# A change to a kernel

A Trainium2 kernel in raw Bass. Each change is traced through the code before it is run; then its result is given, and at the end why.

## The inputs

From the reference program:

~~~python
kernel_name = 'mk_adaln_ffn_d1_seqx_r4_5cbd36'
~~~

The reference program's inputs, by name, type and shape:

~~~text
x: float32 [32, 256, 256]
cond_2048: float32 [32, 512]
L0_cond_q_weight: float32 [256, 256]
L0_cond_k_weight: float32 [256, 256]
L0_cond_v_weight: float32 [256, 256]
L0_cond_w_weight: float32 [256, 256]
L0_cond_u_weight: float32 [256, 256]
L0_ffn_Wr: float32 [256, 8]
L0_ffn_W1: float32 [8, 256, 1024]
L0_ffn_W3: float32 [8, 256, 1024]
L0_ffn_W2: float32 [8, 1024, 256]
~~~

## The kernel

This version passes the check below. Parts that the changes do not touch are left out, as marked.

~~~python
from contextlib import ExitStack
import concourse.bass as bass
from concourse import mybir
ALU = mybir.AluOpType
ACT = mybir.ActivationFunctionType
AX = mybir.AxisListType
F32 = mybir.dt.float32
F32R = mybir.dt.float32r
BF16 = mybir.dt.bfloat16
I32 = mybir.dt.int32
U32 = mybir.dt.uint32
P = 128
B, S, D = 32, 256, 256
H, HD = 16, 16
NE, F, TOPK = 8, 1024, 2
T = B * S
CAP = -(-T * TOPK * 5 // (4 * NE))
C = D // P
# ... lines 19 to 21 left out
NBLK = CAP // BLK
# ... lines 23 to 53 stand in the diff
    def __init__(self, first, step=0, i=None):
        self.first, self.step, self.i = first, step, i
# ... lines 56 to 62 left out
    def value(self):
        return max(self.first, 0) if self.i is None else self.i * self.step + self.first
# ... lines 65 to 73 stand in the diff
    with ExitStack() as ctx:
# ... lines 75 to 77 left out
        def sb_attention(name, shape, dt=F32):
            return phase.enter_context(nc.sbuf_tensor(name, shape, dt))
        def pb(name):
            return ctx.enter_context(nc.psum_tensor(name, [P, 512], F32))
        def sem(name):
# ... lines 83 to 89 stand in the diff
        before = sb("before", [P, P], BF16)
# ... lines 91 to 102 left out
        wT = [sb_attention(f"wT{n}", [P, C, D]) for n in range(5)]
# ... lines 104 to 107 left out
        dcoef = [sb_attention(f"dcoef{n}", [P, C, B]) for n in range(5)]
# ... lines 109 to 114 left out
        rstd = sb_attention("rstd", [P, C])
# ... lines 116 to 123 stand in the diff
        vaug = [sb_attention(f"vaug{p}", [P, C, H, VW]) for p in (0, 1)]
        qst = [sb_attention(f"qst{p}", [P, H, S], BF16) for p in (0, 1)]
        kst = [sb_attention(f"kst{p}", [P, H, S], BF16) for p in (0, 1)]
        mx = sb_attention("mx", [P, C, H])
        nm = sb_attention("nm", [H, 3, S], BF16)
        nrest = sb_attention("nrest", [H, S])
        probs = [sb_attention(f"probs{n}", [P, C, S]) for n in range(8)]
# ... lines 131 to 133 left out
        on = sb_attention("on", [P, C, D])
        oT = sb_attention("oT", [P, C, S])
# ... lines 136 to 138 left out
        lg = sb_attention("lg", [P, C, NE])
# ... lines 140 to 167 left out
        banks = [pb(f"bank{n}") for n in range(8)]
        gen = banks[0:2]
        sc_ps = banks[2:4]
        st_ps = banks[4:6]
        o_ps = banks[6:8]
        gen3 = [g[:, :].rearrange("p (c n) -> p c n", c=C) for g in gen]
        filled = [sem(f"bank{n}_filled") for n in (0, 1)]
        drained = [sem(f"bank{n}_drained") for n in (0, 1)]
        w_in = sem("w_in")
# ... lines 177 to 182 stand in the diff
        numbers_ready = sem("numbers_ready")
# ... lines 184 to 194 left out
        q1_ready = sem("q1_ready")
        k1_ready = sem("k1_ready")
        q2_ready = sem("q2_ready")
# ... lines 198 to 205 stand in the diff
        n2_ready = sem("n2_ready")
        n3_ready = sem("n3_ready")
        nm_in = sem("nm_in")
        t_filled = sem("t_filled")
        p_ready = sem("p_ready")
        av_done = sem("av_done")
# ... lines 212 to 251 left out
        WQ, WK, WV, WW, WU = range(5)
        block = ctx.enter_context(nc.Block())
        def at(i, j):
# ... lines 255 to 257 left out
        def pieces_at(i, j):
            if j % NBLK not in (1, 2, 3) or (isinstance(i, int) and j >= NBLK):
                return None, ()
            p, n = j // NBLK, 2 * (j % NBLK - 1)
# ... lines 262 to 276 stand in the diff
            for n, w in enumerate(weights):
                sp.dma_start(wload[n][:, :, :], w.rearrange("(c p) i -> p c i", p=P)).then_inc(w_in, 16)
            sp.dma_start(cond_sb[:, :], cond).then_inc(small_in, 16)
# ... lines 280 to 315 stand in the diff
            def load_expert(e):
                for n, src in enumerate((w1, w3)):
                    sp.dma_start(w_raw[:, n, :].rearrange("p (c f) -> p c f", c=C),
                                 src[bass.ds(e.value, 1), :, :].rearrange("e (c p) f -> p (e c) f", p=P))\
                        .then_inc(w_raw_in, 16)
                sp.dma_start(w_raw[:, 2, :].rearrange("p (c d) -> p c d", c=FC),
                             w2[bass.ds(e.value, 1), :, :].rearrange("e (c p) d -> p (e c) d", p=P))\
                    .then_inc(w_raw_in, 16)
# ... lines 324 to 348 stand in the diff
            sp.wait_ge(adds_out, NE * NBLK * JT * 16)
            sp.wait_ge(y_out, B * 16)
        @block.gpsimd
        def _(pool):
# ... lines 353 to 355 left out
            pool.affine_select(out=ident[:, :], in_=ident[:, :], compare_op=ALU.not_equal, fill=1.0, base=0,
                               pattern=[[-1, P]], channel_multiplier=1).then_inc(const_ready, 1)
# ... lines 358 to 360 left out
            pool.memset(minus_half[:, :], -0.5).then_inc(const_ready, 1)
            pool.iota(expert_no_i[:, :], pattern=[[1, NE]], base=0, channel_multiplier=0).then_inc(const_ready, 1)
            pool.iota(token_no[:, :], pattern=[[P, C]], base=0, channel_multiplier=1).then_inc(const_ready, 1)
# ... lines 364 to 366 left out
            pool.memset(empty[:, :, 0], T).then_inc(const_ready, 1)
            pool.memset(empty[:, :, 1], 0).then_inc(const_ready, 1)
# ... lines 369 to 375 stand in the diff
                pool.wait_ge(set_drained, n + 7)
                pool.tensor_tensor(dcoef[n][:, :, :], dcoef[n][:, :, :],
                                   minus_half[:, :].rearrange("p (c b) -> p c b", c=C), ALU.pow)\
                    .then_inc(roots_ready, 1)
            def scale_x(t, p):
                pool.wait_ge(x_in[p], (t * 16 + (32 - 16 * p)).value)
                pool.wait_ge(xn_ready, t.value)
                pool.tensor_tensor(xs[:, :, :], x_tok[p][:, :, :],
                                   s1_all[p][:, :].unsqueeze(1).to_broadcast([P, C, D]), ALU.mult)\
                    .then_inc(xs_ready, 1)
            def inverse_root(t):
                pool.wait_ge(var_ready, (t + 1).value)
# ... lines 388 to 405 stand in the diff
                        pool.indirect_dma_start(
                            out=slots, out_offset=bass.IndirectOffsetOnAxis(ap=slot_i[:, c, k:k + 1], axis=0),
                            in_=entry[:, c, k, :], in_offset=None, bounds_check=NE * CAP - 1, oob_is_err=False)\
                            .then_inc(entries_out, 16)
            def pro():
                for t, p in ((Count(0), 0), (Count(1), 1)):
# ... lines 412 to 429 stand in the diff
                        out=xe[b][:, j, :], out_offset=None, in_=y_rows,
                        in_offset=bass.IndirectOffsetOnAxis(ap=tab[b][:, j, 0:1].bitcast(U32), axis=0),
# ... lines 432 to 438 stand in the diff
                    pool.indirect_dma_start(
                        out=out_rows, out_offset=bass.IndirectOffsetOnAxis(ap=tab[b][:, j, 0:1].bitcast(U32), axis=0),
                        in_=ye[:, j, :], in_offset=None, bounds_check=T - 1, oob_is_err=False,
                        compute_op=ALU.add).then_inc(adds_out, 16)
            def last():
                pool.wait_ge(entries_out, B * C * TOPK * 16)
                pool.wait_ge(y_out, B * 16)
# ... lines 446 to 448 left out
                def blocks(i, more):
                    for j in range(2 * NBLK):
                        if more or j < 2 * NBLK - 1:
# ... lines 452 to 458 stand in the diff
                blocks(NE // 2 - 1, False)
            slots_of(pool, pro, slot, last)
        @block.scalar
        def _(act):
            act.wait_ge(d_ready, 3)
            def ev_xT(t, p):
                b = BANK["xT"]
                act.wait_ge(filled[b], uses("xT", t).value)
                act.activation(xT[:, :, :], gen3[b], ACT.Copy).then_inc(drained[b], 1)
            def first_part(t, p, use, n, parts, first):
# ... lines 469 to 479 stand in the diff
                for c in range(C):
# ... lines 481 to 493 stand in the diff
                    .then_inc(o_drained, 1)
            def ev_oT(t, p):
                b = BANK["oT"]
                act.wait_ge(filled[b], uses("oT", t).value)
                act.activation(oT[:, :, :], gen3[b], ACT.Copy).then_inc(drained[b], 1)
            def ev_u(t, p):
                b = BANK["u"]
                act.wait_ge(filled[b], uses("u", t).value)
                for c in range(C):
                    ins = act.activation(skipT[:, c, :], gen3[b][:, c, :], ACT.Copy,
                                         scale=dcoef[WU][:, c, bass.ds(t.value, 1)])
                ins.then_inc(drained[b], 1)
            def ev_y(t, p):
                b = BANK["y"]
                act.wait_ge(y_out, (t * 16).value)
                act.wait_ge(filled[b], uses("y", t).value)
                act.activation(y_tok[:, :, :], gen3[b], ACT.Copy).then_inc(drained[b], 1)
            def ex_gap(t, p):
                act.wait_ge(gap_ready, (t + 1).value)
                act.wait_ge(pr_ready, t.value)
                act.activation(ex[:, :], gap[:, :], ACT.Exp).then_inc(ex_ready, 1)
# ... lines 515 to 523 stand in the diff
                act.wait_ge(w_raw_in, (e * 48 + 48).value)
                act.activation(piece(w_hi[p], n), piece(w_raw, n), ACT.Copy).then_inc(w_hi_ready, 1)
            def take_high(nb):
                act.wait_ge(up_filled, (nb * FC).value)
                for c in range(C):
                    act.wait_ge(xeT_filled, (nb * C + (c + 1)).value)
                    act.activation(xeT_hi[:, c, :], gen[c][:, :], ACT.Copy).then_inc(xeT_hi_ready, 1)
# ... lines 531 to 558 stand in the diff
                    nb = at(i, j)
                    for f in range(FC):
                        act.wait_ge(up_filled, (nb * FC + (f + 1)).value)
                        act.activation(sg[f % 2][:, :], banks[2 + f % 2][:, :], ACT.Silu).then_inc(sg_ready, 1)
# ... lines 563 to 582 left out
            slots_of(act, pro, slot, last)
# ... lines 584 to 591 stand in the diff
            dve.wait_ge(numbers_ready, 2)
            dve.tensor_scalar(expert_base[:, :], expert_no[:, :], float(CAP), None, ALU.mult).then_inc(d_ready, 1)
            dve.wait_ge(set_filled, 1)
            dve.tensor_copy(condT[:, :, :], banks[2][:, 0:4 * B].rearrange("p (c b) -> p c b", c=4))\
                .then_inc(set_drained, 1)
            dve.wait_ge(set_drained, 1)
# ... lines 598 to 605 stand in the diff
                dve.wait_ge(set_filled, n + 7)
                ps = banks[2 + n % 2][:, 0:C * B].rearrange("p (c b) -> p c b", c=C)
                dve.tensor_scalar(dcoef[n][:, :, :], ps, 1e-8, None, ALU.add).then_inc(set_drained, 1)
            dve.wait_ge(roots_ready, 5)
            dve.tensor_scalar(dcoef[WQ][:, :, :], dcoef[WQ][:, :, :], HD ** -0.5, None, ALU.mult).then_inc(d_ready, 1)
# ... lines 611 to 613 left out
            def norm(t, p):
                dve.wait_ge(xs_ready, (t + 1).value)
                for c in range(C):
# ... lines 617 to 623 stand in the diff
                ins.then_inc(aggr_ready, 1)
# ... lines 625 to 631 left out
            def rest(t, p, use, n, parts, rst, first, third):
                b = BANK[use]
                dve.wait_ge(first, (t + 1).value)
# ... lines 635 to 641 stand in the diff
                b = BANK["v"]
                dve.wait_ge(av_done, ((t - 1) * 4).value)
                dve.wait_ge(filled[b], uses("v", t).value)
# ... lines 645 to 655 stand in the diff
                dve.wait_ge(nm_in, (t * 48).value)
                dve.wait_ge(filled[b], uses("maxT", t).value)
                dve.tensor_scalar(nm[:, 0, :], ps, -1.0, None, ALU.mult).then_inc(n1_ready, 1)
                dve.wait_ge(n1_ready, (t + 1).value)
                dve.scalar_tensor_tensor(out=nrest[:, :], in0=ps, scalar=-1.0, in1=nm[:, 0, :],
                                         op0=ALU.mult, op1=ALU.subtract).then_inc(drained[b], 1)
                dve.wait_ge(drained[b], uses("maxT", t).value)
# ... lines 663 to 665 left out
            def normalise(t, p, c):
                use = ("o2a", "o2b")[c]
# ... lines 668 to 675 left out
            def ev_w(t, p):
                b = BANK["w"]
                dve.wait_ge(filled[b], uses("w", t).value)
                dve.wait_ge(drained[BANK["u"]], uses("u", t).value)
                for c in range(C):
                    ins = dve.scalar_tensor_tensor(out=yT[:, c, :], in0=gen3[b][:, c, :],
                                                   scalar=dcoef[WW][:, c, bass.ds(t.value, 1)], in1=skipT[:, c, :],
                                                   op0=ALU.mult, op1=ALU.add)
                ins.then_inc(drained[b], 1)
            def choose(t, p):
                b = BANK["lg"]
                dve.wait_ge(filled[b], uses("lg", t).value)
# ... lines 688 to 700 stand in the diff
                ins.then_inc(idx_ready, 1)
                dve.wait_ge(ex_ready, t.value)
                dve.tensor_tensor(gap[:, :], top8[:, :, 1], top8[:, :, 0], ALU.subtract).then_inc(gap_ready, 1)
# ... lines 704 to 713 left out
            def route(t, p):
# ... lines 715 to 753 left out
                dve.tensor_scalar(token_f[:, :], token_f[:, :], float(S), None, ALU.add).then_inc(token_read, 1)
                dve.wait_ge(token_read, (t * 2 + 2).value)
            def pro():
                for t, p in ((Count(0), 0), (Count(1), 1)):
# ... lines 758 to 787 stand in the diff
                dve.tensor_tensor(piece(w_lo[p], n), piece(w_raw, n), piece(w_hi[p], n), ALU.subtract)\
# ... lines 789 to 826 left out
                blocks(NE // 2 - 1, False)
# ... lines 828 to 834 stand in the diff
            ins.then_inc(set_filled, 1)
            pe.wait_ge(w_in, 5 * 16)
            for n in range(5):
                pe.wait_ge(set_drained, n)
# ... lines 839 to 867 left out
            def a_xT(t, p):
                b = begin("xT", t)
                pe.wait_ge(xn_ready, (t + 1).value)
                transposes(gen3[b], xn).then_inc(filled[b], 1)
            def a_proj(t, p, use, n):
                pe.wait_ge(drained[BANK["xT"]], uses("xT", t).value)
                project(begin(use, t), wT[n], xT)
            def a_v(t, p):
# ... lines 876 to 905 stand in the diff
                pe.wait_ge(p_ready, (t * H + (4 * g + 4)).value)
# ... lines 907 to 912 left out
                ins.then_inc(av_done, 1)
            def d_o2(t, p, c):
                use = ("o2a", "o2b")[c]
                b = begin(use, t)
                pe.wait_ge(o_drained, (t * 2 + 2).value)
                for g in range(4):
                    ins = pe.transpose(gen[b][:, g * P:(g + 1) * P], oTa[:, g, c * P:(c + 1) * P], ident[:, :])
                ins.then_inc(filled[b], 1)
            def d_oT(t, p):
                b = begin("oT", t)
                pe.wait_ge(drained[BANK["o2a"]], uses("o2a", t).value)
                pe.wait_ge(drained[BANK["o2b"]], uses("o2b", t).value)
                transposes(gen3[b], on).then_inc(filled[b], 1)
            def d_w(t, p):
                b = begin("w", t)
                pe.wait_ge(drained[BANK["oT"]], uses("oT", t).value)
                project(b, wT[WW], oT)
            def d_u(t, p):
                project(begin("u", t), wT[WU], vT[p])
            def d_y(t, p):
                b = begin("y", t)
                pe.wait_ge(drained[BANK["w"]], uses("w", t).value)
# ... lines 935 to 940 stand in the diff
                                        start=(k == 0), stop=(k == C - 1))
                ins.then_inc(filled[b], 1)
            def r_counts(t, p):
                b = begin("rt", t)
                pe.wait_ge(chosen_ready, (t + 1).value)
                pe.matmul(gen[b][:, 0:C * NE], before[:, :], chosen[:, :, :].rearrange("p c e -> p (c e)"),
                          start=True, stop=True)
                pe.matmul(gen[b][:, C * NE:2 * C * NE], ones[:, :], chosen[:, :, :].rearrange("p c e -> p (c e)"),
                          start=True, stop=True).then_inc(filled[b], 1)
            def pro():
                pe.wait_ge(d_ready, 3)
                for t, p in ((Count(0), 0), (Count(1), 1)):
                    a_xT(t, p)
# ... lines 954 to 990 stand in the diff
                for c in range(C):
# ... lines 992 to 1020 left out
            def blocks(i, more):
                for j in range(2 * NBLK):
# ... lines 1023 to 1027 left out
                    half = Count(i * NBLK + (j + 1) // 2) if isinstance(i, int) else Count((j + 1) // 2, NBLK, i)
# ... lines 1029 to 1056 left out
~~~

## The check

Each version is built for the chip and then run in the instruction-level simulator with its race detector on. The run must end, and the outputs must be finite and agree with the reference within bounds. A version can fail by a data race, a semaphore race, a deadlock, NaN or inf, wrong values, a read of memory that it has not written, or a refusal by the build. The simulator fills memory that was never written with NaN and refuses most reads of bytes that still belong to an earlier tile.

## Change 1, to the kernel above

~~~diff
--- before.py
+++ after.py
@@ -23,31 +23,33 @@
 PIECES = 6
 PIECE = 3 * C * F // PIECES
 assert NBLK * BLK == CAP and S == D == C * P
+CONSTANTS = 14
 CLAMP = 10000.0
 FAR = 65536.0
-Q_PARTS = (0, 0, 1, 0, 2, 1)
-K_PARTS = (0, 1, 0, 2, 0, 1)
-KS = HD * len(Q_PARTS)
+Q_RUNS = ((0, 3, 0, False), (3, 2, 0, False), (5, 1, 0, False))
+K_RUNS = ((0, 3, 0, True), (3, 2, 1, True), (5, 1, 2, True))
+KS = HD * 6
 KM = KS + 3
+STACK_LOADS = sum(pairs if same else 1 for _, pairs, _, same in Q_RUNS + K_RUNS)
+HG = H // C
+LAG = 4
 VW = 32
-BANK = {"maxT": 1, "o2a": 0, "o2b": 1, "xT": 0, "oT": 1, "q": 0, "w": 1, "u": 0,
-        "k": 1, "y": 0, "lg": 1, "vT": 0, "v": 1, "rt": 0}
-A_USES = ("xT", "q", "k", "vT", "v")
-SLOT_USES = ("maxT", "o2a", "o2b", "xT", "oT", "q", "w", "u", "k", "y", "lg", "vT", "v", "rt")
+BANK = {"xT": 0, "o2a": 1, "o2b": 0, "q": 1, "k": 0, "oT": 1, "w": 0, "lg": 1, "y": 0, "u": 1,
+        "vT": 0, "rt": 1, "v": 0, "maxT": 1}
+SLOT_USES = (("xT", 2), ("o2a", -1), ("o2b", -1), ("q", 2), ("k", 2), ("oT", -1), ("w", -1), ("lg", -1),
+             ("y", -1), ("u", 0), ("vT", 2), ("rt", -1), ("v", 1), ("maxT", 1))
+PRO_USES = (("xT", 0), ("q", 0), ("k", 0), ("vT", 0), ("v", 0), ("xT", 1), ("q", 1), ("k", 1), ("vT", 1), ("maxT", 0))
 def bank_counts():
     n, at = [0, 0], {}
     def use(name, t):
         n[BANK[name]] += 1
         at[name, t] = n[BANK[name]]
-    for t in (0, 1):
-        for u in A_USES:
-            use(u, t)
-    use("maxT", 0)
-    for s in range(B):
-        for u in SLOT_USES:
-            t = s + 2 if u in A_USES else s + 1 if u == "maxT" else s
-            if t < B:
-                use(u, t)
+    for name, t in PRO_USES:
+        use(name, t)
+    for s in range(B + 1):
+        for name, ahead_by in SLOT_USES:
+            if 0 <= s + ahead_by < B:
+                use(name, s + ahead_by)
     return at, n
 COUNTS, BANK_TOTAL = bank_counts()
 class Count:
@@ -65,9 +67,9 @@
 def uses(name, t):
     if t.i is None:
         return Count(COUNTS[name, t.first])
-    ahead = COUNTS[name, t.first + t.step] - COUNTS[name, t.first]
-    assert ahead == COUNTS[name, t.first + 2 * t.step] - COUNTS[name, t.first + t.step]
-    return Count(COUNTS[name, t.first], ahead, t.i)
+    at = [COUNTS[name, t.first + n * t.step] for n in (1, 2, 3)]
+    assert at[2] - at[1] == at[1] - at[0]
+    return Count(2 * at[0] - at[1], at[1] - at[0], t.i)
 def ahead(eng, count):
     return count.value if count.i is None else eng.compute_val(count.value)
 def adaln_moe(nc, x, cond, wq, wk, wv, ww, wu, wr, w1, w3, w2, out):
@@ -83,7 +85,7 @@
             return ctx.enter_context(nc.semaphore(name))
         y_rows = nc.dram_tensor("y_rows", [T, D], F32, kind="Internal").ap()
         slots = nc.dram_tensor("slot_table", [NE * CAP, 2], I32, kind="Internal").ap()
-        parts_rows = nc.dram_tensor("parts_rows", [2, 2, 3, D, S], BF16, kind="Internal").ap()
+        parts_rows = nc.dram_tensor("parts_rows", [2, 2, C, 3, P, S], BF16, kind="Internal").ap()
         x_rows = x.rearrange("b s d -> (b s) d")
         out_rows = out.rearrange("b s d -> (b s) d")
         ident = sb("ident", [P, P])
@@ -116,8 +118,8 @@
         minus_half = sb_attention("minus_half", [P, C * B])
         xn = sb_attention("xn", [P, C, D])
         xT = sb_attention("xT", [P, C, S])
-        qparts = sb_attention("qparts", [P, 3, C, S], BF16)
-        kparts = sb_attention("kparts", [P, 3, C, S], BF16)
+        qparts = sb_attention("qparts", [P, C, 3, S], BF16)
+        kparts = sb_attention("kparts", [P, C, 3, S], BF16)
         qrest = sb_attention("qrest", [P, C, S])
         krest = sb_attention("krest", [P, C, S])
         vT = [sb_attention(f"vT{p}", [P, C, S]) for p in (0, 1)]
@@ -177,6 +179,7 @@
         small_in = sem("small_in")
         const_ready = sem("const_ready")
         const_step = sem("const_step")
+        rows_zero = sem("rows_zero")
         set_filled = sem("set_filled")
         set_drained = sem("set_drained")
         sq_ready = sem("sq_ready")
@@ -198,8 +201,8 @@
         k2_ready = sem("k2_ready")
         q3_ready = sem("q3_ready")
         k3_ready = sem("k3_ready")
-        parts_out = sem("parts_out")
-        stack_in = [sem(f"stack_in{p}") for p in (0, 1)]
+        parts_out = [sem(f"{n}_parts_out") for n in "qk"]
+        stack_in = [[sem(f"stack{half}_in{p}") for p in (0, 1)] for half in range(C)]
         s_filled = sem("s_filled")
         s_drained = sem("s_drained")
         n1_ready = sem("n1_ready")
@@ -262,15 +265,17 @@
             return (Count(2 * i + p + 1) if isinstance(i, int) else Count(p + 1, 2, i)), (n, n + 1)
         def last_one(i, j):
             return isinstance(i, int) and j == 2 * NBLK - 1
+        def has(s, ahead_by):
+            return s.i is not None or 0 <= s.first + ahead_by < B
         def slots_of(eng, pro, slot, last):
             pro()
-            for p in (0, 1):
-                slot(Count(p), p, True)
-            with eng.Fori(1, B // 2 - 1) as i:
-                for p in (0, 1):
-                    slot(Count(p, 2, i), p, True)
-            for p in (0, 1):
-                slot(Count(B - 2 + p), p, False)
+            for s in (0, 1, 2):
+                slot(Count(s), s % 2)
+            with eng.Fori(1, (B - 4) // 2) as i:
+                slot(Count(1, 2, i), 1)
+                slot(Count(2, 2, i), 0)
+            for s in range(B - 3, B + 1):
+                slot(Count(s), s % 2)
             last()
         @block.sync
         def _(sp):
@@ -280,36 +285,41 @@
             sp.dma_start(wr_sb[:, :, :], wr.rearrange("(c p) e -> p c e", p=P)).then_inc(small_in, 16)
             def load_x(t, p):
                 met = ahead(sp, t - 1)
-                sp.wait_ge(const_ready, 12)
+                sp.wait_ge(const_ready, CONSTANTS)
                 sp.wait_ge(xs_ready, met)
                 sp.dma_start(x_tok[p][:, :, :], x[bass.ds(t.value, 1), :, :].rearrange("b (c p) d -> p (b c) d", p=P))\
                     .then_inc(x_in[p], 16)
                 sp.dma_start(s1_all[p][:, :], cond[bass.ds(t.value, 1), 0:D].to_broadcast([P, D])).then_inc(x_in[p], 16)
-            def stack(t, p):
-                for parts, st, first, third, n0, order in (
-                        (qparts, qst, q1_ready, q3_ready, 1, Q_PARTS), (kparts, kst, k1_ready, k3_ready, 2, K_PARTS)):
+            def store_parts(t, p):
+                for n, (parts, first, third) in enumerate(((qparts, q1_ready, q3_ready), (kparts, k1_ready, k3_ready))):
                     sp.wait_ge(first, (t + 1).value)
                     sp.wait_ge(third, (t + 1).value)
-                    sp.dma_start(parts_rows[n0 - 1, p].rearrange("n (c p) s -> p n c s", p=P), parts[:, :, :, :])\
-                        .then_inc(parts_out, 16)
-                    met = ahead(sp, t * 32 + 16 * n0)
-                    sp.wait_ge(const_ready, 12)
-                    sp.wait_ge(parts_out, met)
-                    sp.wait_ge(t_filled, ((t - 1) * H).value)
-                    for n, part in enumerate(order):
-                        sp.dma_start(st[p][n * HD:(n + 1) * HD, :, :],
-                                     parts_rows[n0 - 1, p, part].rearrange("(h d) s -> d h s", d=HD))\
-                            .then_inc(stack_in[p], 16)
+                    sp.dma_start(parts_rows[n, p].rearrange("c n m s -> m c n s"), parts[:, :, :, :])\
+                        .then_inc(parts_out[n], 16)
+            def load_stack(t, p, half):
+                met = ahead(sp, t * 16 + 16)
+                sp.wait_ge(const_ready, CONSTANTS)
+                sp.wait_ge(parts_out[0], met)
+                sp.wait_ge(parts_out[1], (t * 16 + 16).value)
+                sp.wait_ge(t_filled, ((t - 2) * H + HG * (half + 1)).value)
+                for n, st, runs in ((0, qst, Q_RUNS), (1, kst, K_RUNS)):
+                    for row, pairs, part, same in runs:
+                        src = parts_rows[n, p, half, part:part + (1 if same else pairs)]\
+                            .rearrange("n (d h) s -> (n d) (h s)", h=HG)
+                        for r in range(pairs if same else 1):
+                            rows = slice((row + r) * HD, (row + (r + 1 if same else pairs)) * HD)
+                            sp.dma_start(st[p][rows, half * HG:(half + 1) * HG, :].rearrange("r h s -> r (h s)"), src)\
+                                .then_inc(stack_in[half][p], 16)
             def max_rows(t, p):
                 met = ahead(sp, t + 1)
-                sp.wait_ge(const_ready, 12)
+                sp.wait_ge(const_ready, CONSTANTS)
                 sp.wait_ge(n3_ready, met)
                 sp.wait_ge(t_filled, ((t - 1) * H).value)
                 for n in range(3):
                     sp.dma_start(qst[p][KS + n:KS + n + 1, :, :], nm[:, n, :]).then_inc(nm_in, 16)
             def store_y(t, p):
                 met = ahead(sp, uses("y", t))
-                sp.wait_ge(const_ready, 12)
+                sp.wait_ge(const_ready, CONSTANTS)
                 sp.wait_ge(drained[BANK["y"]], met)
                 sp.dma_start(y_rows[bass.ds((t * S).value, S), :].rearrange("(c p) d -> p c d", p=P), y_tok[:, :, :])\
                     .then_inc(y_out, 16)
@@ -324,25 +334,35 @@
             def pro():
                 load_x(Count(0), 0)
                 load_x(Count(1), 1)
-                stack(Count(0), 0)
+                store_parts(Count(0), 0)
+                load_stack(Count(0), 0, 0)
+                load_stack(Count(0), 0, 1)
+                load_x(Count(2), 0)
+                store_parts(Count(1), 1)
+                load_stack(Count(1), 1, 0)
                 max_rows(Count(0), 0)
-                stack(Count(1), 1)
+                load_stack(Count(1), 1, 1)
                 sp.dma_start(out_rows.rearrange("(p n) d -> p (n d)", p=P),
                              x_rows.rearrange("(p n) d -> p (n d)", p=P)).then_inc(out_is_x, 16)
                 load_expert(Count(0))
-            def slot(s, p, more):
-                if more:
-                    load_x(s + 2, p)
-                if more or p == 0:
+            def slot(s, p):
+                if has(s, 3):
+                    load_x(s + 3, 1 - p)
+                if has(s, 2):
+                    store_parts(s + 2, p)
+                if has(s, -1):
+                    store_y(s - 1, 1 - p)
+                if has(s, 2):
+                    load_stack(s + 2, p, 0)
+                if has(s, 1):
                     max_rows(s + 1, 1 - p)
-                if more:
-                    stack(s + 2, p)
-                store_y(s, p)
+                if has(s, 2):
+                    load_stack(s + 2, p, 1)
             def last():
                 with sp.Fori(1, NE) as i:
                     e = Count(0, 1, i)
                     met = ahead(sp, e * PIECES)
-                    sp.wait_ge(const_ready, 12)
+                    sp.wait_ge(const_ready, CONSTANTS)
                     sp.wait_ge(w_lo_ready, met)
                     load_expert(e)
             slots_of(sp, pro, slot, last)
@@ -369,7 +389,7 @@
             pool.wait_ge(const_step, 4)
             for p in (0, 1):
                 pool.memset(vaug[p][:, :, :, HD:HD + 1], 1.0).then_inc(const_ready, 1)
-            pool.wait_ge(const_ready, 12)
+            pool.wait_ge(const_ready, CONSTANTS)
             pool.dma_start(slots.rearrange("(p n) w -> p (n w)", p=P), empty[:, :, :].rearrange("p n w -> p (n w)"))\
                 .then_inc(table_empty, 16)
             for n in range(5):
@@ -388,18 +408,18 @@
                 pool.tensor_tensor(rstd[:, :], var[:, :], minus_half[:, 0:C], ALU.pow).then_inc(rstd_ready, 1)
             def small_parts(t, use, parts, rest, second, third):
                 met = ahead(pool, uses(use, t))
-                pool.wait_ge(const_ready, 12)
+                pool.wait_ge(const_ready, CONSTANTS)
                 pool.wait_ge(drained[BANK[use]], met)
-                pool.tensor_copy(parts[:, 1, :, :], rest[:, :, :]).then_inc(second, 1)
+                pool.tensor_copy(parts[:, :, 1, :], rest[:, :, :]).then_inc(second, 1)
                 pool.wait_ge(second, (t + 1).value)
-                pool.tensor_tensor(parts[:, 2, :, :], rest[:, :, :], parts[:, 1, :, :], ALU.subtract)\
+                pool.tensor_tensor(parts[:, :, 2, :], rest[:, :, :], parts[:, :, 1, :], ALU.subtract)\
                     .then_inc(third, 1)
             def split(t, p):
                 small_parts(t, "q", qparts, qrest, q2_ready, q3_ready)
                 small_parts(t, "k", kparts, krest, k2_ready, k3_ready)
             def enter(t, p):
                 met = ahead(pool, t + 1)
-                pool.wait_ge(const_ready, 12)
+                pool.wait_ge(const_ready, CONSTANTS)
                 pool.wait_ge(entry_ready, met)
                 for c in range(C):
                     for k in range(TOPK):
@@ -412,18 +432,23 @@
                     scale_x(t, p)
                     inverse_root(t)
                     split(t, p)
+                scale_x(Count(2), 0)
+                inverse_root(Count(2))
                 pool.wait_ge(table_empty, 16)
-            def slot(s, p, more):
-                if more:
-                    scale_x(s + 2, p)
-                    inverse_root(s + 2)
+            def slot(s, p):
+                if has(s, 2):
                     split(s + 2, p)
-                enter(s, p)
+                if has(s, 3):
+                    scale_x(s + 3, 1 - p)
+                if has(s, -1):
+                    enter(s - 1, 1 - p)
+                if has(s, 3):
+                    inverse_root(s + 3)
             def fetch(nb, b):
                 pool.dma_start(tab[b][:, :, :], slots[bass.ds((nb * BLK).value, BLK), :].rearrange("(p j) w -> p j w", j=JT))\
                     .then_inc(tab_in, 16)
                 met = ahead(pool, nb * 16 + 16)
-                pool.wait_ge(const_ready, 12)
+                pool.wait_ge(const_ready, CONSTANTS)
                 pool.wait_ge(tab_in, met)
                 for j in range(JT):
                     pool.indirect_dma_start(
@@ -432,7 +457,7 @@
                         bounds_check=T - 1, oob_is_err=False).then_inc(xe_in[b], 16)
             def add(nb, b):
                 met = ahead(pool, nb + 1)
-                pool.wait_ge(const_ready, 12)
+                pool.wait_ge(const_ready, CONSTANTS)
                 pool.wait_ge(ye_act, met)
                 pool.wait_ge(ye_dve, (nb + 1).value)
                 for j in range(JT):
@@ -452,7 +477,7 @@
                             fetch(at(i, j + 1), (j + 1) % 2)
                         add(at(i, j), j % 2)
                         met = ahead(pool, (at(i, j) + 1) * (JT * 16))
-                        pool.wait_ge(const_ready, 12)
+                        pool.wait_ge(const_ready, CONSTANTS)
                         pool.wait_ge(adds_out, met)
                 with pool.Fori(0, NE // 2 - 1) as i:
                     blocks(i, True)
@@ -469,11 +494,11 @@
                 b = BANK[use]
                 act.wait_ge(filled[b], uses(use, t).value)
                 for c in range(C):
-                    ins = act.activation(parts[:, 0, c, :], gen3[b][:, c, :], ACT.Copy,
+                    ins = act.activation(parts[:, c, 0, :], gen3[b][:, c, :], ACT.Copy,
                                          scale=dcoef[n][:, c, bass.ds(t.value, 1)])
                 ins.then_inc(first, 1)
             def parts_free(t, n):
-                act.wait_ge(parts_out, (t * 32 - (32 - 16 * n)).value)
+                act.wait_ge(parts_out[n], (t * 16).value)
             def ev_vT(t, p):
                 b = BANK["vT"]
                 act.wait_ge(filled[b], uses("vT", t).value)
@@ -481,13 +506,12 @@
                     ins = act.activation(vT[p][:, c, :], gen3[b][:, c, :], ACT.Copy,
                                          scale=dcoef[WV][:, c, bass.ds(t.value, 1)])
                 ins.then_inc(drained[b], 1)
-            def exps(t, p, g):
-                if g >= 2:
-                    act.wait_ge(av_done, (t * 4 + (g - 1)).value)
-                for h in range(4 * g, 4 * g + 4):
-                    act.wait_ge(t_filled, (t * H + (h + 1)).value)
-                    act.activation(probs[h % 8][:, :, :], st_ps[h % 2][:, :].rearrange("p (c q) -> p c q", c=C),
-                                   ACT.Exp).then_inc(p_ready, 1)
+            def exps(t, p, h):
+                if h in (8, 12):
+                    act.wait_ge(av_done, (t * 4 + (h // 4 - 1)).value)
+                act.wait_ge(t_filled, (t * H + (h + 1)).value)
+                act.activation(probs[h % 8][:, :, :], st_ps[h % 2][:, :].rearrange("p (c q) -> p c q", c=C),
+                               ACT.Exp).then_inc(p_ready, 1)
             def ev_o(t, p, n):
                 act.wait_ge(av_done, (t * 4 + (2 * n + 2)).value)
                 act.activation(oTa[:, 2 * n:2 * n + 2, :], o_ps[n][:, :].rearrange("p (g q) -> p g q", g=2), ACT.Copy)\
@@ -515,9 +539,9 @@
             def pro():
                 for t, p in ((Count(0), 0), (Count(1), 1)):
                     ev_xT(t, p)
+                    parts_free(t, 0)
+                    first_part(t, p, "q", WQ, qparts, q1_ready)
                     parts_free(t, 1)
-                    first_part(t, p, "q", WQ, qparts, q1_ready)
-                    parts_free(t, 2)
                     first_part(t, p, "k", WK, kparts, k1_ready)
                     ev_vT(t, p)
             def split_high(e, p, n):
@@ -531,28 +555,34 @@
             def hidden_high(nb, f):
                 act.wait_ge(h_ready, (nb * FC + (f + 1)).value)
                 act.activation(hid_hi[:, f, :], hid[f % 2][:, :], ACT.Copy).then_inc(h_hi_ready, 1)
-            def slot(s, p, more):
-                for g in range(4):
-                    exps(s, p, g)
-                    if g == 3:
+            def slot(s, p):
+                for i in range(H + LAG):
+                    if i >= LAG and has(s, 0):
+                        exps(s, p, i - LAG)
+                    if i == 0 and has(s, 2):
+                        ev_xT(s + 2, p)
+                    if i == 2 and has(s, 2):
+                        parts_free(s + 2, 0)
+                        first_part(s + 2, p, "q", WQ, qparts, q1_ready)
+                    if i == 3 and has(s, 2):
+                        parts_free(s + 2, 1)
+                        first_part(s + 2, p, "k", WK, kparts, k1_ready)
+                    if i == 4 and has(s, -1):
+                        ev_oT(s - 1, 1 - p)
+                    if i == 9 and has(s, -1):
+                        ev_y(s - 1, 1 - p)
+                    if i == 10 and has(s, 0):
+                        ev_u(s, p)
+                    if i == 11 and has(s, 2):
+                        ev_vT(s + 2, p)
+                    if i == 12 and has(s, -1):
+                        ex_gap(s - 1, 1 - p)
+                    if i == 14 and has(s, 0):
                         ev_o(s, p, 0)
-                ev_o(s, p, 1)
-                if more:
-                    ev_xT(s + 2, p)
-                ev_oT(s, p)
-                if more:
-                    parts_free(s + 2, 1)
-                    first_part(s + 2, p, "q", WQ, qparts, q1_ready)
-                ev_u(s, p)
-                if more:
-                    parts_free(s + 2, 2)
-                    first_part(s + 2, p, "k", WK, kparts, k1_ready)
-                ev_y(s, p)
-                ex_gap(s, p)
-                if more:
-                    ev_vT(s + 2, p)
-                if s.i is None and s.first == 1:
-                    for n in range(PIECES):
+                if has(s, 0):
+                    ev_o(s, p, 1)
+                for n in range(PIECES):
+                    if s.i is None and s.first == B - 2 + n // 2:
                         split_high(Count(0), 0, n)
             def blocks(i, more):
                 for j in range(2 * NBLK):
@@ -584,8 +614,12 @@
         @block.vector
         def _(dve):
             for p in (0, 1):
+                dve.memset(kst[p][KS:P, :, :], 0.0).then_inc(rows_zero, 1)
+                dve.memset(qst[p][KS:P, :, :], 0.0).then_inc(const_ready, 1)
+            dve.wait_ge(rows_zero, 2)
+            for p in (0, 1):
                 dve.memset(kst[p][KS:KM, :, :], 1.0).then_inc(const_ready, 1)
-            dve.wait_ge(const_ready, 12)
+            dve.wait_ge(const_ready, CONSTANTS)
             dve.tensor_copy(expert_no[:, :], expert_no_i[:, :]).then_inc(numbers_ready, 1)
             dve.tensor_copy(token_f[:, :], token_no[:, :]).then_inc(numbers_ready, 1)
             dve.memset(base[:, 0, :], 0.0).then_inc(base_step, 1)
@@ -598,8 +632,14 @@
             dve.tensor_tensor(condsq[:, :, :], condT[:, :, :], condT[:, :, :], ALU.mult).then_inc(sq_ready, 1)
             for n in range(5):
                 dve.wait_ge(set_filled, n + 2)
-                dve.tensor_copy(wT[n][:, :, :], banks[2 + (n + 1) % 2][:, :].rearrange("p (c o) -> p c o", c=C))\
-                    .then_inc(set_drained, 1)
+                src = banks[2 + (n + 1) % 2][:, :].rearrange("p (c o) -> p c o", c=C)
+                for c in range(C):
+                    if n in (WQ, WK):
+                        dst = wT[n][:, c, :].rearrange("p (k d h) -> p k h d", k=C, d=HD)
+                        ins = dve.tensor_copy(dst, src[:, c, :].rearrange("p (k h d) -> p k h d", k=C, d=HD))
+                    else:
+                        ins = dve.tensor_copy(wT[n][:, c, :], src[:, c, :])
+                ins.then_inc(set_drained, 1)
                 dve.wait_ge(set_drained, n + 2)
                 dve.tensor_tensor(squares[n][:, :, :], wT[n][:, :, :], wT[n][:, :, :], ALU.mult).then_inc(sq_ready, 1)
             for n in range(5):
@@ -617,7 +657,7 @@
                     ins = dve.bn_stats(stats[:, c, :], xs[:, c, :])
                 ins.then_inc(stats_ready, 1)
                 met = ahead(dve, t + 1)
-                dve.wait_ge(const_ready, 12)
+                dve.wait_ge(const_ready, CONSTANTS)
                 dve.wait_ge(stats_ready, met)
                 for c in range(C):
                     ins = dve.bn_aggr(mv[:, c, :], stats[:, c, :])
@@ -635,7 +675,7 @@
                 dve.wait_ge(third, t.value)
                 for c in range(C):
                     ins = dve.scalar_tensor_tensor(out=rst[:, c, :], in0=gen3[b][:, c, :],
-                                                   scalar=dcoef[n][:, c, bass.ds(t.value, 1)], in1=parts[:, 0, c, :],
+                                                   scalar=dcoef[n][:, c, bass.ds(t.value, 1)], in1=parts[:, c, 0, :],
                                                    op0=ALU.mult, op1=ALU.subtract)
                 ins.then_inc(drained[b], 1)
             def ev_v(t, p):
@@ -645,11 +685,10 @@
                 for c in range(C):
                     ins = dve.tensor_copy(vaug[p][:, c, :, 0:HD], gen3[b][:, c, :].rearrange("p (h d) -> p h d", d=HD))
                 ins.then_inc(drained[b], 1)
-            def maxima(t, p, g):
-                for h in range(4 * g, 4 * g + 4):
-                    dve.wait_ge(s_filled, (t * H + (h + 1)).value)
-                    dve.tensor_reduce(mx[:, :, h], sc_ps[h % 2][:, :].rearrange("p (c k) -> p c k", c=C), AX.X, ALU.max)\
-                        .then_inc(s_drained, 1)
+            def maxima(t, p, h):
+                dve.wait_ge(s_filled, (t * H + (h + 1)).value)
+                dve.tensor_reduce(mx[:, :, h], sc_ps[h % 2][:, :].rearrange("p (c k) -> p c k", c=C), AX.X, ALU.max)\
+                    .then_inc(s_drained, 1)
             def minus_max(t, p):
                 b = BANK["maxT"]
                 ps = gen[b][0:H, 0:S]
@@ -688,13 +727,13 @@
                 dve.tensor_scalar(lg[:, :, :], gen[b][:, 0:C * NE].rearrange("p (c e) -> p c e", c=C), CLAMP, -CLAMP,
                                   ALU.min, ALU.max).then_inc(drained[b], 1)
                 met = ahead(dve, uses("lg", t))
-                dve.wait_ge(const_ready, 12)
+                dve.wait_ge(const_ready, CONSTANTS)
                 dve.wait_ge(drained[b], met)
                 for c in range(C):
                     ins = dve.max(top8[:, c, :], lg[:, c, :])
                 ins.then_inc(top_ready, 1)
                 met = ahead(dve, t + 1)
-                dve.wait_ge(const_ready, 12)
+                dve.wait_ge(const_ready, CONSTANTS)
                 dve.wait_ge(top_ready, met)
                 for c in range(C):
                     ins = dve.max_index(idx8[:, c, :], top8[:, c, :], lg[:, c, :])
@@ -758,30 +797,38 @@
                     norm(t, p)
                     rest(t, p, "q", WQ, qparts, qrest, q1_ready, q3_ready)
                     rest(t, p, "k", WK, kparts, krest, k1_ready, k3_ready)
-                    ev_v(t, p)
-                for g in range(4):
-                    maxima(Count(0), 0, g)
+                    if p == 0:
+                        ev_v(t, p)
+                for h in range(H):
+                    maxima(Count(0), 0, h)
                 minus_max(Count(0), 0)
-            def slot(s, p, more):
-                if more:
-                    norm(s + 2, p)
-                if more or p == 0:
-                    for g in range(4):
-                        maxima(s + 1, 1 - p, g)
-                    minus_max(s + 1, 1 - p)
-                normalise(s, p, 0)
-                normalise(s, p, 1)
-                if more:
-                    rest(s + 2, p, "q", WQ, qparts, qrest, q1_ready, q3_ready)
-                ev_w(s, p)
-                if more:
-                    rest(s + 2, p, "k", WK, kparts, krest, k1_ready, k3_ready)
-                choose(s, p)
-                if more:
-                    ev_v(s + 2, p)
-                route(s, p)
-                if s.i is None and s.first == 1:
-                    for n in range(PIECES):
+                norm(Count(2), 0)
+            def slot(s, p):
+                for i in range(H + LAG):
+                    if i < H and has(s, 1):
+                        maxima(s + 1, 1 - p, i)
+                    if i == 1 and has(s, -1):
+                        normalise(s - 1, 1 - p, 0)
+                    if i == 2 and has(s, -1):
+                        normalise(s - 1, 1 - p, 1)
+                    if i == 3 and has(s, 2):
+                        rest(s + 2, p, "q", WQ, qparts, qrest, q1_ready, q3_ready)
+                    if i == 4 and has(s, 2):
+                        rest(s + 2, p, "k", WK, kparts, krest, k1_ready, k3_ready)
+                    if i == 7 and has(s, -1):
+                        ev_w(s - 1, 1 - p)
+                    if i == 9 and has(s, -1):
+                        choose(s - 1, 1 - p)
+                    if i == 13 and has(s, -1):
+                        route(s - 1, 1 - p)
+                    if i == 14 and has(s, 1):
+                        ev_v(s + 1, 1 - p)
+                    if i == 15 and has(s, 1):
+                        minus_max(s + 1, 1 - p)
+                    if i == 16 and has(s, 3):
+                        norm(s + 3, 1 - p)
+                for n in range(PIECES):
+                    if s.i is None and s.first == B - 2 + n // 2:
                         split_low(Count(0), 0, n)
             def split_low(e, p, n):
                 dve.wait_ge(w_hi_ready, (e * PIECES + (n + 1)).value)
@@ -828,7 +875,7 @@
             slots_of(dve, pro, slot, last)
         @block.tensor
         def _(pe):
-            pe.wait_ge(const_ready, 12)
+            pe.wait_ge(const_ready, CONSTANTS)
             pe.wait_ge(small_in, 32)
             for c in range(4):
                 ins = pe.transpose(banks[2][:, c * B:(c + 1) * B], cond_sb[:, c * P:(c + 1) * P], ident[0:B, 0:B])
@@ -876,30 +923,28 @@
                 b = begin("v", t)
                 pe.wait_ge(drained[BANK["vT"]], uses("vT", t).value)
                 transposes(gen3[b], vT[p]).then_inc(filled[b], 1)
-            def scores(t, p, g):
-                if g == 0:
-                    pe.wait_ge(stack_in[p], (t * 96 + (192 - 96 * p)).value)
-                for h in range(4 * g, 4 * g + 4):
-                    pe.wait_ge(s_drained, (t * H + (h - 1)).value)
-                    for c in range(C):
-                        ins = pe.matmul(sc_ps[h % 2][:, c * S:(c + 1) * S], qst[p][0:KS, h, c * P:(c + 1) * P],
-                                        kst[p][0:KS, h, :], start=True, stop=True)
-                    ins.then_inc(s_filled, 1)
+            def scores(t, p, h):
+                if h % HG == 0:
+                    pe.wait_ge(stack_in[h // HG][p], (t * (8 * STACK_LOADS) + (16 - 8 * p) * STACK_LOADS).value)
+                pe.wait_ge(s_drained, (t * H + (h - 1)).value)
+                for c in range(C):
+                    ins = pe.matmul(sc_ps[h % 2][:, c * S:(c + 1) * S], qst[p][0:KS, h, c * P:(c + 1) * P],
+                                    kst[p][0:KS, h, :], start=True, stop=True)
+                ins.then_inc(s_filled, 1)
             def max_t(t, p):
                 b = begin("maxT", t)
                 pe.wait_ge(s_drained, (t * H + H).value)
                 for c in range(C):
                     ins = pe.transpose(gen[b][0:H, c * P:(c + 1) * P], mx[:, c, :], ident[:, :])
                 ins.then_inc(filled[b], 1)
-            def shifted(t, p, g):
-                if g == 0:
+            def shifted(t, p, h):
+                if h == 0:
                     pe.wait_ge(nm_in, (t * 48 + 48).value)
-                for h in range(4 * g, 4 * g + 4):
-                    pe.wait_ge(p_ready, (t * H + (h - 1 if h >= 2 else 0)).value)
-                    for c in range(C):
-                        ins = pe.matmul(st_ps[h % 2][:, c * S:(c + 1) * S], kst[p][0:KM, h, c * P:(c + 1) * P],
-                                        qst[p][0:KM, h, :], start=True, stop=True)
-                    ins.then_inc(t_filled, 1)
+                pe.wait_ge(p_ready, (t * H + (h - 1 if h >= 2 else 0)).value)
+                for c in range(C):
+                    ins = pe.matmul(st_ps[h % 2][:, c * S:(c + 1) * S], kst[p][:, h, c * P:(c + 1) * P],
+                                    qst[p][:, h, :], start=True, stop=True)
+                ins.then_inc(t_filled, 1)
             def values(t, p, g):
                 if g == 0:
                     pe.wait_ge(o_drained, (t * 2).value)
@@ -935,6 +980,7 @@
                 transposes(gen3[b], yT).then_inc(filled[b], 1)
             def d_lg(t, p):
                 b = begin("lg", t)
+                pe.wait_ge(drained[BANK["w"]], uses("w", t).value)
                 for c in range(C):
                     for k in range(C):
                         ins = pe.matmul(gen[b][:, c * NE:(c + 1) * NE], yT[:, k, c * P:(c + 1) * P], wr_sb[:, k, :],
@@ -954,37 +1000,47 @@
                     a_proj(t, p, "q", WQ)
                     a_proj(t, p, "k", WK)
                     a_proj(t, p, "vT", WV)
-                    a_v(t, p)
-                for g in range(4):
-                    scores(Count(0), 0, g)
+                    if p == 0:
+                        a_v(t, p)
+                for h in range(H):
+                    scores(Count(0), 0, h)
                 max_t(Count(0), 0)
-            def slot(s, p, more):
-                for g in range(5):
-                    if g < 4:
-                        shifted(s, p, g)
-                    if g >= 1:
-                        if more or p == 0:
-                            scores(s + 1, 1 - p, g - 1)
-                        values(s, p, g - 1)
-                if more or p == 0:
-                    max_t(s + 1, 1 - p)
-                d_o2(s, p, 0)
-                d_o2(s, p, 1)
-                if more:
-                    a_xT(s + 2, p)
-                d_oT(s, p)
-                if more:
-                    a_proj(s + 2, p, "q", WQ)
-                d_w(s, p)
-                d_u(s, p)
-                if more:
-                    a_proj(s + 2, p, "k", WK)
-                d_y(s, p)
-                d_lg(s, p)
-                if more:
-                    a_proj(s + 2, p, "vT", WV)
-                    a_v(s + 2, p)
-                r_counts(s, p)
+            def slot(s, p):
+                for i in range(H + LAG):
+                    if i < H and has(s, 1):
+                        scores(s + 1, 1 - p, i)
+                    if i >= LAG and has(s, 0):
+                        shifted(s, p, i - LAG)
+                    if i in (9, 13, 17, 19) and has(s, 0):
+                        values(s, p, {9: 0, 13: 1, 17: 2, 19: 3}[i])
+                    if i == 0 and has(s, 2):
+                        a_xT(s + 2, p)
+                    if i == 1 and has(s, -1):
+                        d_o2(s - 1, 1 - p, 0)
+                    if i == 2 and has(s, -1):
+                        d_o2(s - 1, 1 - p, 1)
+                    if i == 2 and has(s, 2):
+                        a_proj(s + 2, p, "q", WQ)
+                    if i == 3 and has(s, 2):
+                        a_proj(s + 2, p, "k", WK)
+                    if i == 4 and has(s, -1):
+                        d_oT(s - 1, 1 - p)
+                    if i == 6 and has(s, -1):
+                        d_w(s - 1, 1 - p)
+                    if i == 8 and has(s, -1):
+                        d_lg(s - 1, 1 - p)
+                    if i == 9 and has(s, -1):
+                        d_y(s - 1, 1 - p)
+                    if i == 10 and has(s, 0):
+                        d_u(s, p)
+                    if i == 11 and has(s, 2):
+                        a_proj(s + 2, p, "vT", WV)
+                    if i == 12 and has(s, -1):
+                        r_counts(s - 1, 1 - p)
+                    if i == 13 and has(s, 1):
+                        a_v(s + 1, 1 - p)
+                    if i == 15 and has(s, 1):
+                        max_t(s + 1, 1 - p)
             def turn(nb, half, b):
                 pe.wait_ge(xeT_lo_ready, (nb * C).value)
                 pe.wait_ge(xe_in[b], ((half + 1) * (JT * 16)).value)
~~~

### Trace

1. Hunks in diff order.
   - Constants: `CONSTANTS` 14, run tables, bank map and use order.
   - `uses` extrapolates from three later counts.
   - `parts_rows` becomes [2,2,C,3,P,S]; `qparts`/`kparts` become [P,C,3,S].
   - New semaphores: `rows_zero`, two `parts_out`, four `stack_in`.
   - `slots_of` covers slots 0 to 32.
   - SP: `store_parts`, `load_stack` and a new slot order.
   - Pool: parts layout and a new slot order.
   - ACT: one head per `exps`, pieces interleaved, `split_high` moved to slots 30 to 32.
   - DVE: zero rows, permuted `wT` copies, interleaving, `split_low` moved.
   - PE: per-head scores, full-height `shifted`, an added wait in `d_lg`, interleaving.

2. Do the runs pair the same products? Q rows use parts 0,1,2,0,1,0 and K rows use 0,0,0,1,1,2. The pairs are 00,10,20,01,11,02. The old tables gave 00,01,10,02,20,11, which is the same set.
   - Loads per half are 3 for q and 3+2+1 for k, so `STACK_LOADS` is 9.
   - One image adds 144 to `stack_in[half][p]`. The wait `t*72+(16-8p)*9` gives 144 at t=0, 144 at t=1 and 288 at t=2. Correct.

3. Does the layout name the right heads? The WQ/WK copy sends (k h d) to (k d h), with h=8 and d=16. Chunk `half`, partition d*8+h therefore holds head half*8+h, element d.
   - `"n (d h) s -> (n d) (h s)"` merges legally: the d stride is 8·256 elements, and 16 of them equal P·S. Each row is a contiguous 2048 elements.
   - The destination `st[p][rows, half*HG:(half+1)*HG, :]` has 8·256 elements per partition. `(r + 1 if same else pairs)` gives 16 rows per repeated part, or 48, 32 and 16 for the spans.
   - `dcoef` is formed from squares of the permuted `wT`, so its scale follows the same order. The copy has three free dimensions from PSUM to SBUF.

4. Are rows 96 to 127 defined for `kst[p][:, h, ...]`? Both stacks get `memset(...[KS:P...], 0.0)` from partition 96. The 1.0 memset waits `rows_zero` 2. Two qst memsets added to the old 12 give 14, and PE waits for 14. `max_rows` also waits for 14 before writing rows 96 to 98, so its data lands after the zeros. Rows 99 to 127 multiply zero by zero.

5. Slots: 0,1,2; the loop runs i=1..13 over 3..28 (the old code's bounds show an exclusive end); then 29..32. `has` always returns true in the loop, and 28+3=31 is the last valid image. `uses` reads the values for i=1,2,3, and `2*at[0]-at[1]` plus i times the difference gives `at[0]` at i=1. Each full slot adds seven uses per bank, so the progression is linear.

6. Does PE issue uses in the counted order? The prologue gives xT,q,k,vT,v for 0, then xT,q,k,vT for 1, then maxT 0, as `PRO_USES` does. In a slot: xT at 0, o2a at 1, o2b and q at 2, k at 3, oT 4, w 6, lg 8, y 9, u 10, vT 11, rt 12, v 13, maxT 15. That is `SLOT_USES`.

7. Deadlock, middle slot s, each bank's previous drain:
   - q needs o2a (DVE 1); k needs o2b (DVE 2); oT needs q (DVE 3); w needs k (DVE 4) and oT (ACT 4).
   - lg needs w (DVE 7); y needs w; u needs lg (DVE 9); vT needs y (ACT 9); rt needs u (ACT 10); v needs vT (ACT 11); maxT needs rt (DVE 13).
   - DVE index i first needs `scores` i, which PE issues at the start of its index i. ACT index i first needs head i-4 of `shifted`, also issued early.
   - PE 13 `shifted` 9 needs exp 7 at ACT 11; `values` 0 at PE 9 needs exp 3 at ACT 7. ACT 12 needs `values` 0. No printed edge points forward.
   - `r_counts` at PE 12 needs `chosen_ready`. Its producing line is left out; if it belonged to `route` at DVE 13, `maxima` 13 would block it. Nothing printed places it there.

8. SP order. `load_stack(s+2,p,0)` needs `t_filled` s·16+8, met at PE 11. `max_rows(s+1)` needs DVE 15 and `t_filled` s·16. `load_stack(s+2,p,1)` needs s·16+16, PE 19. That last load is first required at PE 8 of slot s+1, so SP is not stuck. In the prologue, `load_x(2)` needs only scale 0, and `max_rows(0)` follows both halves of image 0.

9. Is `parts_rows[n,p]` overwritten while image s is still being loaded? `store_parts(s+2)` waits `q1_ready`, set after ACT saw PE's projection in slot s. PE had waited `stack_in` for both halves of image s in slot s-1. The chain closes the question, and also orders the `stack_in` increments of s+2 behind the wait for s.

10. SBUF stacks: heads of a half are rewritten after `(t-2)*H + HG*(half+1)`, hence after that half of `shifted(t-2)`. The Trainium skill's TensorE page states that matmuls start and complete in program order, so the earlier `scores` reads are done too. Parts buffers are protected by `parts_out[n] >= t*16`, split by q and k.

11. `ev_v(s+1)` writes `vaug[1-p]` after `av_done` s·4, all of `values(s-1)`. Does `values(s)` see image s? xT at PE 0 takes bank 0 after v(s) drained; in slots 30 and 31 o2b does so instead. The body of `begin` is left out, but its role as the bank gate is kept from the passing code's calls.

12. `vT[p]` for s is read by `d_u` at PE 10 before the vT projection at 11, so `ev_vT(s+2)` comes later. `skipT`: the next u needs lg drained, after `ev_w`. `yT`: `d_lg` now runs before `d_y`, and its added wait on w covers that. `oTa`: `ev_o(s,0)` waits `values` 1, behind both `d_o2`. `probs`: heads 8 and 12 wait for groups 0 and 1; the slot's final `ev_o` covers the next slot's first eight heads.

13. Pool: `scale_x(s+3)` needs x loaded at the head of SP's slot, and norm s+2 from slot s-1. `inverse_root` follows `enter(s-1)`, which needs route at DVE 13; norm is at DVE 16. `load_x(s+3)` waits `xs_ready` s+2, so image s+1 in that buffer has been read. `xn` is rewritten at DVE 16, after `rest` at 3 depended on PE's read.

14. Tail: slot 32 runs only the s-1 pieces. The six split pieces fall two each in slots 30, 31 and 32 on ACT and DVE alike, so `w_hi_ready` matches `n+1`. `store_y` reaches B·16 for `last`.

15. The riskiest new access is the half-stack rewrite, closed by the `t_filled` wait in `load_stack`; the DRAM reuse is closed by step 9. No fault was found. What remains is the unseen `chosen_ready` producer, where a deadlock would be the likeliest failure. The forecast is that the version passes.

Verdict before the run: it passes the check (chance of passing: 84 in 100).

### Result

The version passed the check.

## Why change 1 passed

A near version failed with a semaphore race:

~~~text
SemaphoreRace: Activation (I-1592) waits for semaphore $131 parts_out >= 16, which can be met by SP (I-69) (incremented it to 16) and also by SP (I-72) (incremented it to 32): on hardware the wait may pass after either.
~~~

From that version to this one:

~~~diff
--- before.py
+++ after.py
@@ -202,5 +202,5 @@
         q3_ready = sem("q3_ready")
         k3_ready = sem("k3_ready")
-        parts_out = sem("parts_out")
+        parts_out = [sem(f"{n}_parts_out") for n in "qk"]
         stack_in = [[sem(f"stack{half}_in{p}") for p in (0, 1)] for half in range(C)]
         s_filled = sem("s_filled")
@@ -296,9 +296,10 @@
                     sp.wait_ge(third, (t + 1).value)
                     sp.dma_start(parts_rows[n, p].rearrange("c n m s -> m c n s"), parts[:, :, :, :])\
-                        .then_inc(parts_out, 16)
+                        .then_inc(parts_out[n], 16)
             def load_stack(t, p, half):
-                met = ahead(sp, t * 32 + 32)
+                met = ahead(sp, t * 16 + 16)
                 sp.wait_ge(const_ready, CONSTANTS)
-                sp.wait_ge(parts_out, met)
+                sp.wait_ge(parts_out[0], met)
+                sp.wait_ge(parts_out[1], (t * 16 + 16).value)
                 sp.wait_ge(t_filled, ((t - 2) * H + HG * (half + 1)).value)
                 for n, st, runs in ((0, qst, Q_RUNS), (1, kst, K_RUNS)):
@@ -498,5 +499,5 @@
                 ins.then_inc(first, 1)
             def parts_free(t, n):
-                act.wait_ge(parts_out, (t * 32 - (32 - 16 * n)).value)
+                act.wait_ge(parts_out[n], (t * 16).value)
             def ev_vT(t, p):
                 b = BANK["vT"]
@@ -539,7 +540,7 @@
                 for t, p in ((Count(0), 0), (Count(1), 1)):
                     ev_xT(t, p)
+                    parts_free(t, 0)
+                    first_part(t, p, "q", WQ, qparts, q1_ready)
                     parts_free(t, 1)
-                    first_part(t, p, "q", WQ, qparts, q1_ready)
-                    parts_free(t, 2)
                     first_part(t, p, "k", WK, kparts, k1_ready)
                     ev_vT(t, p)
@@ -562,8 +563,8 @@
                         ev_xT(s + 2, p)
                     if i == 2 and has(s, 2):
-                        parts_free(s + 2, 1)
+                        parts_free(s + 2, 0)
                         first_part(s + 2, p, "q", WQ, qparts, q1_ready)
                     if i == 3 and has(s, 2):
-                        parts_free(s + 2, 2)
+                        parts_free(s + 2, 1)
                         first_part(s + 2, p, "k", WK, kparts, k1_ready)
                     if i == 4 and has(s, -1):
~~~

The easiest place to break was the completion count of the two part stores. `store_parts` now issues the q store and the k store with no wait on the first between them. The old `stack` had `sp.wait_ge(parts_out, met)` after each store, so the second increment came only after the first had been seen; that protected the shared `parts_out`.

The near version kept one `parts_out` for both stores. For image 1, `parts_free(t, 1)` waited for 1·32 − (32 − 16) = 16. The message says that either SP I-69 (to 16) or I-72 (to 32) can meet this; they are likely the q and k stores of image 0. ACT could then rewrite `qparts` while the q store still reads it.

Here `.then_inc(parts_out[n], 16)` and `parts_out[n], (t * 16).value` give each stream its own count. The next q store waits `q1_ready`, which ACT raises only after `parts_free`, so one q store at a time is outstanding; k likewise. `load_stack` waits for both.

The rule comes from the message. The Trainium skill's DMA page supports it: increments of two DMAs in flight on one semaphore can mix, so a wait can pass before the earlier one is done.

On a chip. No chip run of this version is shown, and a pass in the simulator leaves that open.

The trace in hindsight. The forecast was right. Step 10 carries the deciding line, "Parts buffers are protected by `parts_out[n] >= t*16`, split by q and k", but only as buffer protection: it does not say that the two stores now overlap, nor that one shared count would be a semaphore race. Step 15 ranked the half-stack rewrite as riskiest instead.

The recount agrees: 9 loads and 144 per half, thresholds 144, 144, 288, fourteen constants, seven uses per bank per slot, pieces in slots 30 to 32.

Step 7 left the `chosen_ready` producer open and step 11 relied on the left-out body of `begin`; the pass settles both for the simulator only.

To carry over. When a change removes the wait between two DMAs that increment one semaphore, check every partial-count wait on it: each increment that the wait does not count must be ordered after the wait or after the increments that it counts. Where neither holds, a semaphore for each stream, with its next increment ordered behind the waiter, is one repair.
